# A change to a kernel

A Trainium2 kernel in raw Bass. Each change is traced through the code before it is run; then its result is given, and at the end why.

## The inputs

From the reference program:

~~~python
kernel_name = 'mk_conv_preact_d2_conv_nchw64_r2_781dd5'
~~~

The reference program's inputs, by name, type and shape:

~~~text
x: float32 [8, 32, 128, 128]
L0_conv_w_x_r: float32 [32, 32, 16]
L0_conv_w_x_i: float32 [32, 32, 16]
L0_conv_w_y_r: float32 [32, 32, 16]
L0_conv_w_y_i: float32 [32, 32, 16]
L0_conv_mix_w: float32 [32, 32]
L0_conv_mix_b: float32 [32]
L1_conv_w_om: float32 [27, 32, 3, 3]
L1_conv_b_om: float32 [27]
L1_conv_weight: float32 [32, 32, 3, 3]
L1_conv_bias: float32 [32]
~~~

## The kernel

This version passes the check below. Parts that the changes do not touch are left out, as marked.

~~~python
import itertools
import concourse.bass as bass
from concourse import mybir
from contextlib import ExitStack
fp32 = mybir.dt.float32
fp16 = mybir.dt.float16
i32 = mybir.dt.int32
u32 = mybir.dt.uint32
ALU = mybir.AluOpType
ACT = mybir.ActivationFunctionType
AX = mybir.AxisListType
C = 32
H = W = 128
IPG = 4
P = IPG * C
HW = H * W
MODES = 16
KS = 3
TAPS = KS * KS
REACH = 2
NSH = 2 * REACH + 1
TILE_R, TILE_C = 2, 4
WIN_R, WIN_C = TILE_R + 2 * REACH, TILE_C + KS - 1 + 2 * REACH
REG = WIN_R * WIN_C
HALF = P // 2
TOP, LEFT = 3, 4
PADR = TOP + H + TOP
PADC = LEFT + W + LEFT
NT = W // TILE_C
NTP = NT // 2
NPAIR = H // TILE_R
NSET = NPAIR + 1
PX = TILE_R * W
OMC = 3 * TAPS
OMG = IPG * C
SQ = NSH * NSH
BLK = 32
QUADS = P // BLK
ROWS = KS * TILE_R
PB = ROWS * IPG
ROUNDS = KS
RPX = PB * BLK
EPX = PB * NTP
# ... lines 44 to 52 stand in the diff
TCH = 4
TPC = NTP // TCH
BN_EPS = 1e-5
XCH = 512
NXC = HW // XCH
# ... lines 58 to 64 stand in the diff
    with ctx:
        def sb(name, shape, dt=fp32):
            return ctx.enter_context(nc.sbuf_tensor(name, shape, dt))
        def pb(name, shape, dt=fp32):
            return ctx.enter_context(nc.psum_tensor(name, shape, dt))
        def sem(name):
            return ctx.enter_context(nc.semaphore(name))
        x1_d = nc.dram_tensor("x1_scratch", (g_count * P, HW), fp32, kind="Internal").ap()
        xh_d = nc.dram_tensor("xh_scratch", (g_count * P, PADR * PADC), fp32, kind="Internal").ap()
        xt_d = nc.dram_tensor("xt_scratch", (g_count * IPG * HW, C), fp32, kind="Internal").ap()
        AW = SLOT * TAPC
# ... lines 76 to 91 stand in the diff
        wsp = sb("wsp", [C, 4, C * MODES])
        mwb = sb("mwb", [P, P])
        mixb_s = sb("mixb_s", [P, 1])
        wom = sb("wom", [KS * C, KS, C])
        bom_s = sb("bom_s", [OMG, 1])
        wc = sb("wc", [P, TAPS, 2 * C])
        bias_s = sb("bias_s", [P, 1])
        perm_s = sb("perm_s", [P, 3 * KS * PB])
        sel_s = sb("sel_s", [P, TILE_R * KS, HALF])
        cols_s = sb("cols_s", [P, 4 + NSH])
# ... lines 102 to 110 left out
        xx = sb("xx", [P, 2, 2, H])
        wm = sb("wm", [P, 2, P])
        zero = sb("zero", [P, TOP * PADC])
        win = sb("win", [P, 2, XHR, PADC])
# ... lines 115 to 124 stand in the diff
        at = [0]
        def take(rows, n, dt=fp32):
            t = big[0:rows, at[0]:at[0] + n]
            at[0] += n
# ... lines 129 to 153 left out
        g_vT = take(KS * C, KS * W)
        g_out = take(C, W)
# ... lines 156 to 165 stand in the diff
        blocks_ld = sem("blocks_ld")
        x_ld = [[sem(f"x_ld{g}_{i}") for i in range(LOADS)] for g in range(g_count)]
# ... lines 168 to 187 left out
        norm1 = sem("norm1")
        xh_done = sem("xh_done")
# ... lines 190 to 196 stand in the diff
        om_act = sem("om_act")
        omT_done = sem("omT_done")
        sub_done = sem("sub_done")
        reach_done = sem("reach_done")
        msk_done = sem("msk_done")
        abs_done = sem("abs_done")
        lin_done = sem("lin_done")
        hats_done = sem("hats_done")
        prod_done = sem("prod_done")
        pt_done = sem("pt_done")
        e_done = sem("e_done")
        e_act = sem("e_act")
        e_dve = sem("e_dve")
        strips_done = sem("strips_done")
        t_done = sem("t_done")
        xt_done = sem("xt_done")
        v_done = sem("v_done")
# ... lines 214 to 219 stand in the diff
        flag_set = sem("flag_set")
        g_const = sem("g_const")
# ... lines 222 to 229 left out
        g_gather = [[sem(f"g_gather{i}_{m}") for m in range(4)] for i in range(images)]
# ... lines 231 to 234 left out
        SETS = g_count * NSET
        LOADROWS = H // LOADS
        LOADCH = NXC // LOADS
# ... lines 238 to 282 stand in the diff
            def load_images(g):
                xg = x[g * IPG:(g + 1) * IPG].rearrange("b c h w -> (b c) (h w)")
                for i in range(LOADS):
                    lo, hi = i * LOADROWS * W, (i + 1) * LOADROWS * W
# ... lines 287 to 315 left out
            for g in range(g_count):
                for i in range(LOADS):
                    lo, hi = i * LOADROWS * W, (i + 1) * LOADROWS * W
                    sp.wait_ge(x1_done, g * NXC + (i + 1) * LOADCH)
                    sp.dma_start(x1_d[g * P:(g + 1) * P, lo:hi], X[g][:, lo:hi]).then_inc(x1_st, 16)
# ... lines 321 to 327 left out
            sp.wait_ge(x1_st, 16 * LOADS * g_count)
            for q in range(2):
# ... lines 330 to 374 stand in the diff
            far = sp.value_load(flag_i[0:1, 0:1], min_val=0, max_val=1)
            with sp.If(far > 0):
                sp.dma_start(g_tab, gtab).then_inc(g_const, 16)
                sp.dma_start(g_bom, bom.rearrange("m o -> o m").to_broadcast([P, OMC])).then_inc(g_const, 16)
# ... lines 379 to 392 left out
                for i in range(images):
                    m = g_sem[i // IPG]
                    at0 = (i % IPG) * H
                    with sp.Fori(0, H) as y:
# ... lines 397 to 399 left out
                        sp.dma_start(g_x1, x1_d[i * C:(i + 1) * C, bass.ds(y * W, W)]).then_inc(m["load"], 16)
                        sp.wait_ge(m["out"], y + (at0 + 1))
                        sp.nop(nofuse=True)
                        sp.dma_start(out[i * C:(i + 1) * C, bass.ds(y * W, W)], g_out).then_inc(m["store"], 16)
# ... lines 404 to 406 left out
        def _(pool):
            for t in (mwb[:, :], wom[:, :, :], bom_s[:, :], zero[:, :], stg[:, :, :, :],
                      reach[:, :], wc[:, :, :], prod[:, :, :, :]):
# ... lines 410 to 460 stand in the diff
            with pool.If(far > 0):
# ... lines 462 to 476 left out
        def _(act):
# ... lines 478 to 485 left out
            def normalize(g, j, q):
                nc.scalar.activation(
# ... lines 488 to 490 left out
                    ACT.Identity, bias=col1[:, g, 7:8], scale=col1[:, g, 6:7]).then_inc(xh_done, 1)
            for g in range(g_count):
                deviation(g, 1)
                act.wait_ge(norm1, g + 1)
                first = 0
                if g == 0:
                    for q in range(2):
                        normalize(g, 0, q)
                    first = 1
                with act.Fori(first, N_XH // 2) as j:
                    for q in range(2):
                        act.wait_ge(xh_st[q], (j + g * (N_XH // 2)) * 16)
# ... lines 503 to 564 stand in the diff
            with act.If(far > 0):
                for i in range(images):
                    m = g_sem[i // IPG]
                    at0 = (i % IPG) * H
                    with act.Fori(0, H) as y:
                        act.wait_ge(m["own"], y * OWN + (at0 * OWN + 1))
                        nc.scalar.activation(g_mask, g_om[:, 2 * TAPS:OMC], ACT.Sigmoid).then_inc(m["act"], 1)
        @block.vector
        def _(dve):
            own = [0]
# ... lines 575 to 638 left out
            for g in range(g_count):
                with dve.Fori(0, NXC // 2) as j:
                    for q in range(2):
# ... lines 642 to 649 left out
                        last.then_inc(x1_rows, 1)
                        dve.wait_ge(x1_rows, k + (g * NXC + 1))
                        nc.vector.bn_stats(stats[:, bass.ds(k, 1), :].rearrange("p a b -> p (a b)"),
                                           X[g][:, bass.ds(j * (2 * XCH) + q * XCH, XCH)]).then_inc(x1_done, 1)
# ... lines 654 to 659 left out
                nc.vector.scalar_tensor_tensor(out=col1[:, g, 7:8], in0=mv[:, g, 0:1], scalar=-1.0,
# ... lines 661 to 713 stand in the diff
            dve.wait_ge(reach_row, 1)
            link(nc.vector.tensor_reduce(flag[:, 0:1], pM[0:1, 0:P], AX.X, ALU.max))
            link(nc.vector.tensor_scalar(flag[:, 1:2], flag[:, 0:1], float(REACH), None, ALU.is_gt))
# ... lines 717 to 719 left out
            with dve.If(far > 0):
                dve.wait_ge(g_const, 64)
                for g in range(g_count):
                    with dve.Fori(0, H) as r:
                        dve.wait_ge(g_row_T, r + (g * H + 1))
                        nc.vector.tensor_copy(g_rowT, pM[:, 0:P]).then_inc(g_row_copied, 1)
# ... lines 726 to 781 left out
                            dve.sem_inc(m["own"], 1)
# ... lines 783 to 788 left out
        def _(pe):
# ... lines 790 to 839 left out
            for g in range(g_count):
# ... lines 841 to 843 left out
                last = mm(pR[:, g:g + 1], mwb[:, :], col1[:, g, 2:3], start=True, stop=True)
# ... lines 845 to 848 left out
            for g in range(g_count):
                first = 0
                if g == 0:
                    for q in range(2):
                        mix(g, 0, q)
                    first = 1
                with pe.Fori(first, NXC // 2) as j:
                    for q in range(2):
# ... lines 857 to 910 stand in the diff
                pe.wait_ge(om_act, n + 1)
                o = pM[:, 0:3 * KS * PB].rearrange("p (f m b) -> p f m b", f=3 * KS, m=ROWS)
                place_of = perm_s[:, :].rearrange("p (f m b) -> p f m b", f=3 * KS, m=ROWS)
                for i, m0, m1 in FILLS:
# ... lines 915 to 965 stand in the diff
            pe.wait_ge(flag_set, 1)
            far = pe.value_load(flag_i[0:1, 0:1], min_val=0, max_val=1)
            with pe.If(far > 0):
                pe.wait_ge(g_const, 64)
                for g in range(g_count):
                    with pe.Fori(0, H) as r:
                        pe.wait_ge(g_row_ld, (r + (g * H + 1)) * 16)
                        nc.tensor.transpose(pM[:, 0:P], g_row, ident[:, :]).then_inc(g_row_T, 1)
# ... lines 974 to 1012 left out
    for f, kx, m, b in itertools.product(range(3), range(KS), range(ROWS), range(IPG)):
# ... lines 1014 to 1016 left out
    for u, sy, sx, i, kx in itertools.product(range(QUADS), range(NSH), range(NSH), range(TILE_R), range(KS)):
# ... lines 1018 to 1029 left out
    order = list(range(0, 2 * TAPS, 2)) + list(range(1, 2 * TAPS, 2)) + list(range(2 * TAPS, 3 * TAPS))
# ... lines 1031 to 1050 left out
~~~

## The check

Each version is built for the chip and then run in the instruction-level simulator with its race detector on. The run must end, and the outputs must be finite and agree with the reference within bounds. A version can fail by a data race, a semaphore race, a deadlock, NaN or inf, wrong values, a read of memory that it has not written, or a refusal by the build. The simulator fills memory that was never written with NaN and refuses most reads of bytes that still belong to an earlier tile.

## Change 1, to the kernel above

~~~diff
--- before.py
+++ after.py
@@ -44,9 +44,11 @@
 SLOT = IPG * NTP
 TAPC = KS * TILE_C * ROWS
 VROW = NT * KS * TILE_C
-VGROUPS = [(0, 5), (5, 10), (10, 16)]
-NG = len(VGROUPS)
 PRE = ROWS // 2
+HTP = NTP // 2
+HSLOT = IPG * HTP
+UNIT = ROWS * HSLOT
+ROUND_OF = (((0, 0), (0, 1)), ((0, 2), (1, 0)), ((1, 1), (1, 2)))
 PLACES = ((1, 0), (0, 0), (0, 1), (0, 2), (1, 2), (1, 1))
 FILLS = ((0, 1, 4), (1, 4, 6), (1, 0, 1))
 RING = 4
@@ -58,7 +60,6 @@
 RPC = XCH // W
 LOADS = 8
 XHR = 8
-UNROLL = 2
 def build(nc, g_count, x, wxr, wxi, wyr, wyi, mixt, mixb, womt, bom, wct, biasc,
           dft, inv, ident_d, perm, sel, cols, gtab, out):
     ctx = ExitStack()
@@ -76,16 +77,18 @@
         VW = ROWS * VROW
         UW = 2 * KS * PB * NSH
         OMW = IPG * TILE_R * PADC
-        sizes = [AW, AW, VW, VW, NTP * P, NTP * P, 2 * RPX, UW, RING * UW, 2 * OMW, 2 * NTP * P]
+        sizes = [AW, VW, NTP * P, KS * RPX, UW, RING * UW, OMW, NTP * P]
         big = sb("big", [P, max(2 * HW, sum(sizes))])
         areas = [big[:, sum(sizes[:i]):sum(sizes[:i + 1])] for i in range(len(sizes))]
         X = [big[:, g * HW:(g + 1) * HW] for g in range(g_count)]
-        A, VS, XT = areas[0:2], areas[2:4], areas[4:6]
-        PT = areas[6].rearrange("p (s n) -> p s n", s=2)
-        U = areas[7]
-        HT = areas[8].rearrange("p (f s n) -> p f s n", f=2 * KS, s=RING)
-        wino = areas[9].rearrange("p (s b r x) -> p s b r x", s=2, b=IPG, r=TILE_R)
-        strips = areas[10].rearrange("p (s t h x) -> p s t h x", s=2, t=NTP, h=2)
+        A = areas[0].rearrange("p (n k) -> p n k", n=SLOT)
+        VS = areas[1].rearrange("p (m k x) -> p m k x", m=ROWS, k=KS)
+        XT = areas[2]
+        PT = areas[3].rearrange("p (s n) -> p s n", s=KS)
+        U = areas[4]
+        HT = areas[5].rearrange("p (f s n) -> p f s n", f=2 * KS, s=RING)
+        wino = areas[6].rearrange("p (b r x) -> p b r x", b=IPG, r=TILE_R)
+        strips = areas[7].rearrange("p (t h x) -> p t h x", t=NTP, h=2)
         ident = sb("ident", [P, P])
         dft_s = sb("dft_s", [H, 2 * MODES])
         inv_s = sb("inv_s", [2 * MODES, H])
@@ -115,10 +118,11 @@
         stg = win
         x1r = sb("x1r", [P, 2, TILE_R, W])
         outs = sb("outs", [P, 2, TILE_R, W])
+        begun = sb("begun", [P, 2, 2, W])
         om_s = sb("om_s", [P, PX])
         msk = sb("msk", [P, 2, KS * PB])
         reach = sb("reach", [P, 2 * KS * PB])
-        prod = sb("prod", [P, 2, PB, BLK])
+        prod = sb("prod", [P, KS, PB, BLK])
         flag = sb("flag", [1, 2])
         flag_i = sb("flag_i", [1, 1], i32)
         rmax = sb("rmax", [P, 1])
@@ -156,10 +160,11 @@
         pE = pb("pE", [P, QUADS * 512])
         pD = [pE[:, i * 512:(i + 1) * 512] for i in range(2)]
         pH = [pE[:, i * 512:(i + 1) * 512] for i in range(2, 4)]
-        pV = [pb(f"pV{i}", [P, 512]) for i in range(2)]
-        pMR = pb("pMR", [P, 2 * 512])
-        pM, pR = pMR[:, 0:512], pMR[:, 512:1024]
-        pO = pMR[:, :].rearrange("p (r n) -> p r n", r=2)[:, :, PX:PX + W]
+        pVV = pb("pVV", [P, 2 * 512])
+        pV = [pVV[:, i * 512:(i + 1) * 512] for i in range(2)]
+        pO = pVV[:, :].rearrange("p (r n) -> p r n", r=2)
+        pM = pb("pM", [P, 512])
+        pR = pb("pR", [P, 512])
         ident_ld = sem("ident_ld")
         const_ld = sem("const_ld")
         zeroed = sem("zeroed")
@@ -190,7 +195,7 @@
         xh_st = [sem(f"xh_st{i}") for i in range(2)]
         pad_st = sem("pad_st")
         win_ld = [sem(f"win_ld{i}") for i in range(2)]
-        wino_ld = [sem(f"wino_ld{i}") for i in range(2)]
+        wino_ld = sem("wino_ld")
         x1_ld = [sem(f"x1_ld{i}") for i in range(2)]
         out_st = [sem(f"out_st{i}") for i in range(2)]
         om_done = sem("om_done")
@@ -214,6 +219,7 @@
         v_act = sem("v_act")
         v_dve = sem("v_dve")
         conv_done = sem("conv_done")
+        conv_read = sem("conv_read")
         out_ready = sem("out_ready")
         reach_col = sem("reach_col")
         reach_row = sem("reach_row")
@@ -238,45 +244,43 @@
         def wait(eng, s, v):
             if not (isinstance(v, int) and v <= 0):
                 eng.wait_ge(s, v)
-        def outs_before(c, g, q=None):
-            if q is None:
-                return c - g
-            return (c - q) - (2 * g if q == 0 else 0)
-        def steps(eng, step, unroll):
-            def stages(N):
-                live = [0 <= N + k < SETS for k in (0, -1, -3, 3, 2, 1, -2)]
-                live[2] = live[2] and (N - 3) % NSET < NPAIR
-                live[6] = live[6] and (N - 2) % NSET < NPAIR
-                return live
+        def of_parity(n, g, q, skipped):
+            return (n - q) - 2 * sum(1 for k in range(2) if (k * NSET + skipped) % 2 == q and
+                                     (k < g or (k == g and skipped == 0)))
+        def steps(eng, step, unroll, apart=False):
             def peeled(first, end):
                 for N in range(first, end):
-                    step(N, N % RING, stages(N), lambda n: divmod(n, NSET))
-            peeled(-3, 5)
-            for g in range(g_count):
-                first, loops = g * NSET + 5, (NSET - 6) // RING * (RING // unroll)
+                    step(N, N % RING, {k: 0 <= N + k < SETS for k in range(-1, 4)}, lambda n: divmod(n, NSET))
+            def looped(first, end, g):
+                loops = (end - first) // unroll
                 with eng.Fori(0, loops) as j:
                     for u in range(unroll):
-                        step(j * unroll + (first + u), (first + u) % RING, [True] * 7,
+                        step(j * unroll + (first + u), (first + u) % RING, {k: True for k in range(-1, 4)},
                              lambda n, g=g: (g, n - g * NSET))
-                peeled(first + loops * unroll, (g + 1) * NSET + 5 if g + 1 < g_count else SETS + 2)
-        def convolved(c, place):
-            if isinstance(c, int):
-                return len([k for k in range(c + 1) if k % NSET < NPAIR])
-            return outs_before(c, place(c)[0]) + 1
-        def evacuate(q, gi, h):
-            t0, t1 = VGROUPS[gi]
-            dst = VS[q].rearrange("p (n x) -> p n x", x=W)[:, :, (h * NTP + t0) * TILE_C:(h * NTP + t1) * TILE_C]
-            return dst, pV[h][:, 0:(t1 - t0) * TAPC].rearrange("p (n x) -> p n x", n=ROWS * KS)
-        def expanded(q, r, h):
-            src = pE[:, h * 1024:(h + 1) * 1024].rearrange("p (a n) -> p a n", a=2)[:, :, 0:EPX]
-            dst = A[q].rearrange("p (n r a m) -> p r a n m", n=SLOT, r=ROUNDS, a=QUADS)
-            return dst[:, r, 2 * h:2 * h + 2], src.rearrange("p a (m n) -> p a n m", n=SLOT)
-        def tiles_of(q, h):
-            w = win[:, q, 0:WIN_R, LEFT - KS + h * NTP * TILE_C:LEFT - KS + h * NTP * TILE_C + WIN_C]
-            return bass.AP(w.tensor, w.offset, [w.ap[0], [TILE_C, NTP], [PADC, WIN_R], [1, WIN_C]])
-        def rounds(on, N, r, ahead):
-            k, rn = divmod(r + ahead, ROUNDS)
-            return (N + k, k, rn) if on[(0, 5)[k]] else None
+                return first + loops * unroll
+            at = -3
+            for g in range(g_count if apart else 1):
+                peeled(at, g * NSET + 5)
+                at = looped(g * NSET + 5, ((g + 1) * NSET if apart else SETS) - 3, g)
+            peeled(at, SETS + 1)
+        def evacuate(k, h):
+            x = (h * NTP + k * TPC) * TILE_C
+            dst = VS.rearrange("p m k x -> p (m k) x")[:, :, x:x + TPC * TILE_C]
+            return dst, pV[h][:, 0:TPC * TAPC].rearrange("p (n x) -> p n x", n=ROWS * KS)
+        def unit_of(j, c, a0):
+            half, kx = ROUND_OF[j][c]
+            dst = A[:, half * HSLOT:(half + 1) * HSLOT, kx * TILE_C * ROWS + a0 * ROWS:kx * TILE_C * ROWS + (a0 + 2) * ROWS]
+            src = pE[:, a0 * 512:(a0 + 2) * 512].rearrange("p (a n) -> p a n", a=2)[:, :, c * UNIT:(c + 1) * UNIT]
+            return dst.rearrange("p n (a m) -> p a n m", a=2), src.rearrange("p a (m n) -> p a n m", m=ROWS)
+        def both_units(j, a0):
+            (d0, s0), (d1, s1) = unit_of(j, 0, a0), unit_of(j, 1, a0)
+            dst = bass.AP(d0.tensor, d0.offset, [d0.ap[0], [d1.offset - d0.offset, 2], *d0.ap[1:]])
+            src = bass.AP(s0.tensor, s0.offset, [s0.ap[0], [s1.offset - s0.offset, 2], *s0.ap[1:]])
+            return dst, src
+        def tiles_of(q, h, half):
+            x = LEFT - KS + (h * NTP + half * HTP) * TILE_C
+            w = win[:, q, 0:WIN_R, x:x + WIN_C]
+            return bass.AP(w.tensor, w.offset, [w.ap[0], [TILE_C, HTP], [PADC, WIN_R], [1, WIN_C]])
         block = ctx.enter_context(nc.Block())
         @block.sync
         def _(sp):
@@ -330,45 +334,43 @@
                 sp.wait_ge(xh_st[q], 16 * (N_XH // 2) * g_count)
             def load_window(n, q, place):
                 g, local = place(n)
-                wait(sp, strips_done, n - 1)
+                wait(sp, strips_done, (n - 1) * 2)
                 sp.nop(nofuse=True)
                 sp.dma_start(win[:, q, 0:WIN_R, :].rearrange("p a b -> p (a b)"),
                              xh_d[g * P:(g + 1) * P, bass.ds(local * (TILE_R * PADC), WIN_R * PADC)]) \
                     .then_inc(win_ld[q], 16)
-            def load_rows(n, q, place):
+            def load_rows(n, place):
                 g, local = place(n)
                 src = local * (TILE_R * PADC)
-                wait(sp, om_done, n - 1)
+                wait(sp, om_done, n)
                 sp.nop(nofuse=True)
                 for ky in range(KS):
                     rows = xh_d[g * P:(g + 1) * P, bass.ds(src + (TOP - 1 + ky) * PADC, TILE_R * PADC)]
-                    sp.dma_start(wino[ky * C:(ky + 1) * C, q, :, :, :].rearrange("c b r x -> c b (r x)"),
-                                 rows.rearrange("(b c) n -> c b n", b=IPG)).then_inc(wino_ld[q], 16)
-            def halves_of(t, g, local, h):
-                return t[g * P:(g + 1) * P, bass.ds(local * PX + h * W, W)].rearrange("(r p) n -> p r n", r=2)
+                    sp.dma_start(wino[ky * C:(ky + 1) * C, :, :, :].rearrange("c b r x -> c b (r x)"),
+                                 rows.rearrange("(b c) n -> c b n", b=IPG)).then_inc(wino_ld, 16)
+            def halves_of(t, g, pair, i):
+                return t[g * P:(g + 1) * P, bass.ds(pair * PX + i * W, W)].rearrange("(r p) n -> p r n", r=2)
             def step(N, s, on, place):
                 q = s % 2
-                if isinstance(N, int) and N == -3:
-                    load_rows(0, 0, place)
-                if not isinstance(N, int) or N + 4 < SETS:
-                    load_rows(N + 4, q, place)
-                if on[5]:
+                if on[1]:
                     load_window(N + 1, 1 - q, place)
-                if on[6]:
-                    g, local = place(N - 2)
-                    wait(sp, out_ready, outs_before(N - 2, g) - 1)
+                g, local = place(N)
+                if on[0] and not (isinstance(local, int) and local == NPAIR):
+                    wait(sp, conv_read, N - 1)
                     sp.nop(nofuse=True)
-                    for h in range(TILE_R):
-                        sp.dma_start(x1r[h * HALF:(h + 1) * HALF, q, :, :], halves_of(x1_d, g, local, h)) \
+                    for i in range(TILE_R):
+                        sp.dma_start(x1r[i * HALF:(i + 1) * HALF, q, :, :], halves_of(x1_d, g, local, i)) \
                             .then_inc(x1_ld[q], 16)
-                if on[2]:
-                    g, local = place(N - 3)
-                    sp.wait_ge(out_ready, outs_before(N - 3, g) + 1)
+                g, local = place(N - 1)
+                if on[-1] and not (isinstance(local, int) and local == 0):
+                    sp.wait_ge(out_ready, N - 1 - g)
                     sp.nop(nofuse=True)
-                    for h in range(TILE_R):
-                        sp.dma_start(halves_of(out, g, local, h), outs[h * HALF:(h + 1) * HALF, 1 - q, :, :]) \
+                    for i in range(TILE_R):
+                        sp.dma_start(halves_of(out, g, local - 1, i), outs[i * HALF:(i + 1) * HALF, 1 - q, :, :]) \
                             .then_inc(out_st[1 - q], 16)
-            steps(sp, step, UNROLL)
+                if on[3]:
+                    load_rows(N + 3, place)
+            steps(sp, step, 2, True)
             for q in range(2):
                 sp.wait_ge(out_st[q], 16 * NPAIR * g_count)
             sp.wait_ge(flag_set, 1)
@@ -410,51 +412,52 @@
                 last = nc.gpsimd.memset(t, 0.0)
             last.then_inc(zeroed, 1)
             ring = HT[:, :, :, :].rearrange("p f s n -> p f (s n)")
-            def product(n, kx, buf, first, end, at):
-                m = end - first
-                hy = ring[:, kx, first * NSH:end * NSH].rearrange("p (m s o) -> p m s o", s=NSH, o=1)
-                hx = ring[:, KS + kx, first * NSH:end * NSH].rearrange("p (m o s) -> p m o s", s=NSH, o=1)
-                shape = [P, m, NSH, NSH]
-                return nc.gpsimd.tensor_tensor(
-                    prod[:, buf, at:at + m, 0:SQ].rearrange("p m (a b) -> p m a b", a=NSH),
-                    hy.to_broadcast(shape), hx.to_broadcast(shape), ALU.mult)
+            def product(n, slot, kx):
+                if kx == 0:
+                    pool.wait_ge(hats_done, n + 1)
+                wait(pool, pt_done, (n - 1) * KS + (kx + 1))
+                pool.nop(nofuse=True)
+                end = slot * PB + PB // 2
+                parts = [(end - PB, end, 0)] if slot else [(RING * PB - PB // 2, RING * PB, 0), (0, end, PB // 2)]
+                for first, last, at in parts:
+                    m = last - first
+                    hy = ring[:, kx, first * NSH:last * NSH].rearrange("p (m s o) -> p m s o", s=NSH, o=1)
+                    hx = ring[:, KS + kx, first * NSH:last * NSH].rearrange("p (m o s) -> p m o s", s=NSH, o=1)
+                    shape = [P, m, NSH, NSH]
+                    made = nc.gpsimd.tensor_tensor(
+                        prod[:, kx, at:at + m, 0:SQ].rearrange("p m (a b) -> p m a b", a=NSH),
+                        hy.to_broadcast(shape), hx.to_broadcast(shape), ALU.mult)
+                made.then_inc(prod_done, 1)
+            def cut_tiles(n, q, half):
+                if half == 0:
+                    pool.wait_ge(win_ld[q], (n - q) * 8 + 16)
+                wait(pool, t_done, (n - 1) * TCH + 2 * half + 2)
+                pool.nop(nofuse=True)
+                for h in range(2):
+                    last = nc.gpsimd.tensor_copy(
+                        strips[:, half * HTP:(half + 1) * HTP, h, 0:REG].rearrange("p t (r x) -> p t r x", r=WIN_R),
+                        tiles_of(q, h, half))
+                last.then_inc(strips_done, 1)
             pool.wait_ge(x1_st, 16 * LOADS * g_count)
             pool.wait_ge(xh_done, N_XH * g_count)
-            nc.gpsimd.memset(strips[:, :, :, :, REG:HALF], 0.0)
+            nc.gpsimd.memset(strips[:, :, :, REG:HALF], 0.0)
             nc.gpsimd.memset(HT[:, :, RING - 1, :], 0.0)
             def step(N, s, on, place):
-                for r in range(ROUNDS):
-                    ahead = rounds(on, N, r, 2)
-                    if ahead:
-                        n, k, rn = ahead
-                        if rn == 0:
-                            pool.wait_ge(hats_done, n + 1)
-                        wait(pool, pt_done, n * ROUNDS + (rn - 1))
-                        pool.nop(nofuse=True)
-                        slot, buf = (s + k) % RING, (s + k + rn) % 2
-                        old, new = (slot * ROWS - PRE) * IPG, slot * PB
-                        if slot:
-                            product(n, rn, buf, old, old + PB, 0).then_inc(prod_done, 1)
-                        else:
-                            product(n, rn, buf, RING * PB - PB // 2, RING * PB, 0)
-                            product(n, rn, buf, 0, PB // 2, PB // 2).then_inc(prod_done, 1)
-                    if on[5] and r == 2:
-                        pool.wait_ge(win_ld[1 - s % 2], (N + 1 - (1 - s % 2)) * 8 + 16)
-                        wait(pool, t_done, N * TCH)
-                        pool.nop(nofuse=True)
-                        for h in range(2):
-                            last = nc.gpsimd.tensor_copy(
-                                strips[:, 1 - s % 2, :, h, 0:REG].rearrange("p t (r x) -> p t r x", r=WIN_R),
-                                tiles_of(1 - s % 2, h))
-                        last.then_inc(strips_done, 1)
-                    if on[4] and r == 2:
-                        pool.wait_ge(lin_done, N + 3)
-                        pool.wait_ge(msk_done, N + 3)
-                        pool.nop(nofuse=True)
-                        hy = HT[:, 0:KS, (s + 2) % RING, :].rearrange("p f (m k) -> p f m k", k=NSH)
-                        m = msk[:, s % 2, :].rearrange("p (f m o) -> p f m o", f=KS, o=1)
-                        nc.gpsimd.tensor_tensor(hy, hy, m.to_broadcast([P, KS, PB, NSH]),
-                                                ALU.mult).then_inc(hats_done, 1)
+                if on[1]:
+                    cut_tiles(N + 1, 1 - s % 2, 0)
+                    product(N + 1, (s + 1) % RING, 0)
+                    cut_tiles(N + 1, 1 - s % 2, 1)
+                    product(N + 1, (s + 1) % RING, 1)
+                if on[2]:
+                    pool.wait_ge(lin_done, N + 3)
+                    pool.wait_ge(msk_done, N + 3)
+                    pool.nop(nofuse=True)
+                    hy = HT[:, 0:KS, (s + 2) % RING, :].rearrange("p f (m k) -> p f m k", k=NSH)
+                    m = msk[:, s % 2, :].rearrange("p (f m o) -> p f m o", f=KS, o=1)
+                    nc.gpsimd.tensor_tensor(hy, hy, m.to_broadcast([P, KS, PB, NSH]),
+                                            ALU.mult).then_inc(hats_done, 1)
+                if on[1]:
+                    product(N + 1, (s + 1) % RING, 2)
             steps(pool, step, RING)
             pool.wait_ge(flag_set, 1)
             far = pool.value_load(flag_i[0:1, 0:1], min_val=0, max_val=1)
@@ -503,62 +506,56 @@
                         normalize(g, j, q)
             act.wait_ge(x1_st, 16 * LOADS * g_count)
             act.wait_ge(blocks_ld, 16 * NBLOCK)
+            def samples(n, k):
+                act.wait_ge(v_done, n * TCH + (k + 1))
+                nc.scalar.activation(*evacuate(k, 0), ACT.Copy).then_inc(v_act, 1)
+            def table(n, j):
+                act.wait_ge(e_done, n * ROUNDS + (j + 1))
+                nc.scalar.activation(*unit_of(j, 0, 0), ACT.Copy)
+                nc.scalar.activation(*unit_of(j, 1, 0), ACT.Copy).then_inc(e_act, 1)
+            def turned(n, k):
+                act.wait_ge(t_done, n * TCH + (k + 1))
+                nc.scalar.activation(XT[:, k * 512:(k + 1) * 512], pR[:, :], ACT.Copy).then_inc(xt_done, 1)
             def step(N, s, on, place):
-                q = s % 2
-                def samples(gi):
-                    act.wait_ge(v_done, (N - 1) * NG + (gi + 1))
-                    if gi == 0:
-                        wait(act, conv_done, convolved(N - 3, place))
-                    nc.scalar.activation(*evacuate(1 - q, gi, 0), ACT.Copy).then_inc(v_act, 1)
-                def turned(k):
-                    act.wait_ge(t_done, N * TCH + (k + 1))
-                    if k == 0:
-                        wait(act, v_done, (N - 1) * NG)
-                    nc.scalar.activation(XT[q][:, k * 512:(k + 1) * 512], pR[:, :], ACT.Copy).then_inc(xt_done, 1)
-                for r in range(ROUNDS):
-                    if on[0]:
-                        act.wait_ge(e_done, N * ROUNDS + (r + 1))
-                        if r == 0:
-                            wait(act, v_done, (N - 1) * NG)
-                        nc.scalar.activation(*expanded(q, r, 0), ACT.Copy).then_inc(e_act, 1)
-                    if r == 0:
-                        if on[1]:
-                            samples(0)
-                        if on[4]:
-                            act.wait_ge(sub_done, N + 3)
-                            nc.scalar.activation(U, U, ACT.Abs).then_inc(abs_done, 1)
-                        if on[0]:
-                            turned(0)
-                    if r == 1:
-                        if on[0]:
-                            turned(1)
-                        if on[3]:
-                            act.wait_ge(om_done, N + 4)
-                            wait(act, omT_done, N + 3)
-                            nc.scalar.activation(
-                                om_s[:, :].rearrange("p (i j t) -> p i j t", i=TILE_R, t=NT),
-                                pM[:, 0:PX].rearrange("p (i t j) -> p i j t", i=TILE_R, t=NT),
-                                ACT.Identity, bias=bom_s[:, 0:1]).then_inc(om_act, 1)
-                        if on[1]:
-                            samples(1)
-                        if on[4]:
-                            act.wait_ge(abs_done, N + 3)
-                            wait(act, prod_done, N * ROUNDS)
-                            nc.scalar.activation(HT[:, :, (s + 2) % RING, :],
-                                                 U.rearrange("p (f n) -> p f n", f=2 * KS), ACT.Relu,
-                                                 bias=cols_s[:, 1:2], scale=-1.0).then_inc(lin_done, 1)
-                        if on[0]:
-                            turned(2)
-                    if r == 2:
-                        if on[3]:
-                            act.wait_ge(omT_done, N + 4)
-                            wait(act, hats_done, N + 2)
-                            nc.scalar.activation(msk[:, 1 - q, :], pM[:, 2 * KS * PB:3 * KS * PB],
-                                                 ACT.Sigmoid).then_inc(msk_done, 1)
-                        if on[0]:
-                            turned(3)
-                        if on[1]:
-                            samples(2)
+                if on[-1]:
+                    samples(N - 1, 2)
+                if on[0]:
+                    table(N, 0)
+                    turned(N, 2)
+                if on[-1]:
+                    samples(N - 1, 3)
+                if on[2]:
+                    act.wait_ge(sub_done, N + 3)
+                    nc.scalar.activation(U, U, ACT.Abs).then_inc(abs_done, 1)
+                if on[0]:
+                    turned(N, 3)
+                    table(N, 1)
+                if on[2]:
+                    act.wait_ge(abs_done, N + 3)
+                    wait(act, prod_done, N * KS)
+                    nc.scalar.activation(HT[:, :, (s + 2) % RING, :],
+                                         U.rearrange("p (f n) -> p f n", f=2 * KS), ACT.Relu,
+                                         bias=cols_s[:, 1:2], scale=-1.0).then_inc(lin_done, 1)
+                if on[3]:
+                    act.wait_ge(om_done, N + 4)
+                    nc.scalar.activation(
+                        om_s[:, :].rearrange("p (i j t) -> p i j t", i=TILE_R, t=NT),
+                        pM[:, 0:PX].rearrange("p (i t j) -> p i j t", i=TILE_R, t=NT),
+                        ACT.Identity, bias=bom_s[:, 0:1]).then_inc(om_act, 1)
+                if on[0]:
+                    samples(N, 0)
+                    table(N, 2)
+                if on[1]:
+                    turned(N + 1, 0)
+                if on[0]:
+                    samples(N, 1)
+                if on[1]:
+                    turned(N + 1, 1)
+                if on[3]:
+                    act.wait_ge(omT_done, N + 4)
+                    wait(act, hats_done, N + 2)
+                    nc.scalar.activation(msk[:, 1 - s % 2, :], pM[:, 2 * KS * PB:3 * KS * PB],
+                                         ACT.Sigmoid).then_inc(msk_done, 1)
             steps(act, step, RING)
             act.wait_ge(flag_set, 1)
             far = act.value_load(flag_i[0:1, 0:1], min_val=0, max_val=1)
@@ -661,53 +658,69 @@
                                                in1=col1[:, g, 6:7], op0=ALU.mult, op1=ALU.mult).then_inc(norm1, 1)
             dve.wait_ge(x1_st, 16 * LOADS * g_count)
             dve.wait_ge(xh_done, N_XH * g_count)
-            def turn(n, rn, buf):
-                dve.wait_ge(prod_done, n * ROUNDS + (rn + 1))
-                wait(dve, e_done, n * ROUNDS + (rn - 1))
-                nc.vector.transpose(PT[:, buf, :], prod[:, buf, :, :].rearrange("p m k -> p (m k)")) \
+            def samples(n, k):
+                dve.wait_ge(v_done, n * TCH + (k + 1))
+                nc.vector.tensor_copy(*evacuate(k, 1)).then_inc(v_dve, 1)
+            def table(n, j):
+                dve.wait_ge(e_done, n * ROUNDS + (j + 1))
+                nc.vector.tensor_copy(*both_units(j, 2)).then_inc(e_dve, 1)
+            def turn(n, kx):
+                dve.wait_ge(prod_done, n * KS + (kx + 1))
+                wait(dve, e_done, (n - 1) * ROUNDS + (2, 3, 3)[kx])
+                nc.vector.transpose(PT[:, kx, :], prod[:, kx, :, :].rearrange("p m k -> p (m k)")) \
                     .then_inc(pt_done, 1)
+            def output(n, q, place):
+                g, local = place(n)
+                first = isinstance(local, int) and local == 0
+                last = isinstance(local, int) and local == NPAIR
+                dve.wait_ge(conv_done, n + 1)
+                if not first:
+                    wait(dve, out_st[q], of_parity(n, g, q, 0) * 16)
+                    nc.vector.scalar_tensor_tensor(out=outs[:, q, :, :], in0=pO[:, :, W:2 * W],
+                                                   scalar=bias_s[:, 0:1], in1=begun[:, 1 - q, :, :],
+                                                   op0=ALU.add, op1=ALU.add).then_inc(out_ready, 1)
+                if not last:
+                    dve.wait_ge(x1_ld[q], of_parity(n, g, q, NPAIR) * 16 + 32)
+                    nc.vector.tensor_tensor(begun[:, q, :, :], pO[:, :, 0:W], x1r[:, q, :, :], ALU.add) \
+                        .then_inc(conv_read, 1)
+                else:
+                    dve.wait_ge(out_ready, n - g)
+                    dve.sem_inc(conv_read, 1)
             def step(N, s, on, place):
-                q = s % 2
-                for r in range(ROUNDS):
-                    ahead = rounds(on, N, r, 1)
-                    if ahead:
-                        n, k, rn = ahead
-                        turn(n, rn, (s + k + rn) % 2)
-                    if on[0]:
-                        dve.wait_ge(e_done, N * ROUNDS + (r + 1))
-                        if r == 0:
-                            wait(dve, v_done, (N - 1) * NG)
-                        nc.vector.tensor_copy(*expanded(q, r, 1)).then_inc(e_dve, 1)
-                    if on[2] and r == 0:
-                        g, _ = place(N - 3)
-                        c = 1 - q
-                        dve.wait_ge(conv_done, outs_before(N - 3, g) + 1)
-                        dve.wait_ge(x1_ld[c], outs_before(N - 3, g, c) * 16 + 32)
-                        m = outs_before(N - 3, g, c) * 16
-                        if not (isinstance(m, int) and m == 0):
-                            dve.wait_ge(out_st[c], m)
-                        nc.vector.scalar_tensor_tensor(out=outs[:, c, :, :], in0=pO,
-                                                       scalar=bias_s[:, 0:1], in1=x1r[:, c, :, :],
-                                                       op0=ALU.add, op1=ALU.add).then_inc(out_ready, 1)
-                    if on[1]:
-                        dve.wait_ge(v_done, (N - 1) * NG + (r + 1))
-                        if r == 0:
-                            wait(dve, conv_done, convolved(N - 3, place))
-                        nc.vector.tensor_copy(*evacuate(1 - q, r, 1)).then_inc(v_dve, 1)
-                    if on[4] and r == 1:
-                        dve.wait_ge(abs_done, N + 3)
-                        nc.vector.tensor_tensor(reach[:, :], U.rearrange("p (m k) -> p m k", k=NSH)[:, :, REACH],
-                                                reach[:, :], ALU.max).then_inc(reach_done, 1)
-                    if on[3] and r == 2:
-                        dve.wait_ge(msk_done, N + 4)
-                        wait(dve, lin_done, N + 3)
-                        wait(dve, reach_done, N + 3)
-                        off = pM[:, 0:2 * KS * PB].rearrange("p (m o) -> p m o", o=1)
-                        shape = [P, 2 * KS * PB, NSH]
-                        grid = cols_s[:, 4:4 + NSH].rearrange("p (a k) -> p a k", a=1)
-                        nc.vector.tensor_tensor(U.rearrange("p (m k) -> p m k", k=NSH), off.to_broadcast(shape),
-                                                grid.to_broadcast(shape), ALU.subtract).then_inc(sub_done, 1)
-            steps(dve, step, UNROLL)
+                if on[-1]:
+                    samples(N - 1, 2)
+                if on[2]:
+                    dve.wait_ge(msk_done, N + 3)
+                    wait(dve, lin_done, N + 2)
+                    wait(dve, reach_done, N + 2)
+                    off = pM[:, 0:2 * KS * PB].rearrange("p (m o) -> p m o", o=1)
+                    shape = [P, 2 * KS * PB, NSH]
+                    grid = cols_s[:, 4:4 + NSH].rearrange("p (a k) -> p a k", a=1)
+                    nc.vector.tensor_tensor(U.rearrange("p (m k) -> p m k", k=NSH), off.to_broadcast(shape),
+                                            grid.to_broadcast(shape), ALU.subtract).then_inc(sub_done, 1)
+                if on[0]:
+                    turn(N, 2)
+                    table(N, 0)
+                if on[-1]:
+                    samples(N - 1, 3)
+                if on[0]:
+                    table(N, 1)
+                if on[-1]:
+                    output(N - 1, 1 - s % 2, place)
+                if on[1]:
+                    turn(N + 1, 0)
+                if on[2]:
+                    dve.wait_ge(abs_done, N + 3)
+                    nc.vector.tensor_tensor(reach[:, :], U.rearrange("p (m k) -> p m k", k=NSH)[:, :, REACH],
+                                            reach[:, :], ALU.max).then_inc(reach_done, 1)
+                if on[0]:
+                    samples(N, 0)
+                    table(N, 2)
+                if on[1]:
+                    turn(N + 1, 1)
+                if on[0]:
+                    samples(N, 1)
+            steps(dve, step, 2, True)
             dve.wait_ge(reach_done, SETS)
             link(nc.vector.tensor_reduce(rmax[:, :], reach[:, :], AX.X, ALU.max))
             nc.vector.tensor_tensor(rmax[:, :], rmax[:, :], cols_s[:, 2:3], ALU.min).then_inc(reach_col, 1)
@@ -857,54 +870,55 @@
                         pe.wait_ge(x1_rows, j * 2 + (g * NXC + q - 1))
                         mix(g, j, q)
             pe.wait_ge(blocks_ld, 16 * NBLOCK)
-            def spread(n, rn, buf):
-                pe.wait_ge(pt_done, n * ROUNDS + (rn + 1))
-                wait(pe, e_act, n * ROUNDS + rn)
-                wait(pe, e_dve, n * ROUNDS + rn)
-                for i2 in range(TILE_R):
-                    for h, u in itertools.product(range(2), range(QUADS)):
-                        part = slice(u * BLK, (u + 1) * BLK)
-                        src = PT[part, buf, :].rearrange("p (m b t) -> p m b t", m=ROWS, b=IPG)
-                        o = pE[h * HALF:(h + 1) * HALF, u * 512:u * 512 + EPX] \
-                            .rearrange("p (m b t) -> p m b t", m=ROWS, b=IPG)
-                        last = mm(o[:, i2::TILE_R], sel_s[part, i2 * KS + rn, :],
-                                  src[:, i2::TILE_R, :, h * NTP:(h + 1) * NTP], start=True, stop=True)
+            def spread(n, j):
+                pe.wait_ge(pt_done, n * KS + (2, 3, 3)[j])
+                wait(pe, e_act, n * ROUNDS + j)
+                wait(pe, e_dve, n * ROUNDS + j)
+                for c, (half, kx) in enumerate(ROUND_OF[j]):
+                    for i2 in range(TILE_R):
+                        for h, u in itertools.product(range(2), range(QUADS)):
+                            part = slice(u * BLK, (u + 1) * BLK)
+                            t0 = h * NTP + half * HTP
+                            src = PT[part, kx, :].rearrange("p (m b t) -> p m b t", m=ROWS, b=IPG)
+                            o = pE[h * HALF:(h + 1) * HALF, u * 512 + c * UNIT:u * 512 + (c + 1) * UNIT] \
+                                .rearrange("p (m b t) -> p m b t", m=ROWS, b=IPG)
+                            last = mm(o[:, i2::TILE_R], sel_s[part, i2 * KS + kx, :],
+                                      src[:, i2::TILE_R, :, t0:t0 + HTP], start=True, stop=True)
                 last.then_inc(e_done, 1)
-            def gather(n, q, gi):
-                if gi == 0:
-                    pe.wait_ge(e_act, n * ROUNDS + ROUNDS)
-                    pe.wait_ge(e_dve, n * ROUNDS + ROUNDS)
-                    pe.wait_ge(xt_done, n * TCH + TCH)
-                wait(pe, v_act, n * NG + gi)
-                wait(pe, v_dve, n * NG + gi)
+            def gather(n, k):
+                half = k // 2
+                pe.wait_ge(e_act, n * ROUNDS + 2 + half)
+                pe.wait_ge(e_dve, n * ROUNDS + 2 + half)
+                pe.wait_ge(xt_done, n * TCH + (k + 1))
+                if k == 0:
+                    wait(pe, conv_read, n)
+                wait(pe, v_act, n * TCH + k)
+                wait(pe, v_dve, n * TCH + k)
                 pe.nop(nofuse=True)
-                t0, t1 = VGROUPS[gi]
-                for t in range(t0, t1):
-                    x = slice((t - t0) * TILE_C, (t - t0 + 1) * TILE_C)
+                for t in range(TPC):
                     for b, h in itertools.product(range(IPG), range(2)):
                         part = slice(h * HALF, h * HALF + REG)
-                        at = (b * NTP + t) * TAPC
-                        o = pV[h][b * C:(b + 1) * C, 0:(t1 - t0) * TAPC]                             .rearrange("p (m k x) -> p k x m", m=ROWS, k=KS)
-                        last = mm(o[:, :, x, :],
-                                  XT[q][part, t * P + b * C:t * P + (b + 1) * C],
-                                  A[q][part, at:at + TAPC], start=True, stop=True)
+                        at = half * HSLOT + b * HTP + k % 2 * TPC + t
+                        o = pV[h][b * C:(b + 1) * C, 0:TPC * TAPC].rearrange("p (m k x) -> p k x m", m=ROWS, k=KS)
+                        x = (k * TPC + t) * P + b * C
+                        last = mm(o[:, :, t * TILE_C:(t + 1) * TILE_C, :], XT[part, x:x + C], A[part, at, :],
+                                  start=True, stop=True)
                 last.then_inc(v_done, 1)
-            def turn_rows(n, q, k):
+            def turn_rows(n, k):
                 wait(pe, xt_done, n * TCH + k)
-                if k == 0:
-                    pe.wait_ge(strips_done, n + 1)
+                pe.wait_ge(strips_done, n * 2 + (k // 2 + 1))
                 for u in range(TPC):
                     last = nc.tensor.transpose(pR[:, u * P:(u + 1) * P],
-                                               strips[:, q, k * TPC + u, :, :].rearrange("p h x -> p (h x)"),
+                                               strips[:, k * TPC + u, :, :].rearrange("p h x -> p (h x)"),
                                                ident[:, :])
                 last.then_inc(t_done, 1)
-            def offsets(n, q):
+            def offsets(n):
                 wait(pe, sub_done, n)
-                pe.wait_ge(wino_ld[q], (n - q) * (8 * KS) + 16 * KS)
+                pe.wait_ge(wino_ld, n * (16 * KS) + 16 * KS)
                 for kx in range(KS):
                     x0 = LEFT - 1 + kx
                     for b in range(IPG):
-                        last = mm(pM[b * C:(b + 1) * C, 0:PX], wom[:, kx, :], wino[0:KS * C, q, b, :, x0:x0 + W],
+                        last = mm(pM[b * C:(b + 1) * C, 0:PX], wom[:, kx, :], wino[0:KS * C, b, :, x0:x0 + W],
                                   start=(kx == 0), stop=(kx == KS - 1))
                 last.then_inc(om_done, 1)
             def turn_offsets(n):
@@ -915,51 +929,55 @@
                     last = mm(o[:, :, m0:m1], om_s[:, i * W:(i + 1) * W], place_of[:, :, m0:m1],
                               start=True, stop=True)
                 last.then_inc(omT_done, 1)
-            def convolve(c, q):
+            def convolve(n):
+                pe.wait_ge(v_act, n * TCH + TCH)
+                pe.wait_ge(v_dve, n * TCH + TCH)
                 pe.nop(nofuse=True)
-                for k, (ky, kx) in enumerate(itertools.product(range(KS), range(KS))):
-                    for i, r in itertools.product(range(TILE_R), range(2)):
-                        at = PLACES.index((i, ky))
-                        own = at < PRE
-                        m = at + PRE if own else at - PRE
-                        src = VS[q if own else 1 - q].rearrange("p (m k x) -> p m k x", m=ROWS, k=KS)
-                        part = slice(r * HALF, (r + 1) * HALF)
-                        last = mm(pO[i * HALF:(i + 1) * HALF, r, :], wc[part, k, :], src[part, m, kx, :], start=(k == 0), stop=(k == TAPS - 1))
+                rows = [[m for m in PLACES[:PRE] + PLACES[PRE:] if m[0] == i] for i in range(TILE_R)]
+                for turn in range(KS):
+                    for kx in range(KS):
+                        for i, r, o in itertools.product(range(TILE_R), range(2), range(2)):
+                            mine = [PLACES.index(p) for p in rows[i]]
+                            ahead = [p for p in mine if p < PRE]
+                            behind = [p for p in mine if p >= PRE]
+                            order = ahead + behind if i == 0 else behind + ahead
+                            at = order[turn]
+                            same = ahead if at < PRE else behind
+                            m = at + PRE if at < PRE else at - PRE
+                            part = slice(r * HALF, (r + 1) * HALF)
+                            c = 0 if at < PRE else W
+                            to = (i * 2 + o) * C
+                            last = mm(pV[r][to:to + C, c:c + W],
+                                      wc[part, PLACES[at][1] * KS + kx, o * C:(o + 1) * C], VS[part, m, kx, :],
+                                      start=(at == same[0] and kx == 0), stop=(at == same[-1] and kx == KS - 1))
                 last.then_inc(conv_done, 1)
             def step(N, s, on, place):
-                q = s % 2
-                done = convolved(N - 3, place)
-                if on[0]:
-                    spread(N, 0, q)
-                if on[2]:
-                    pe.wait_ge(v_act, (N - 1) * NG)
-                    pe.wait_ge(v_dve, (N - 1) * NG)
-                    wait(pe, sub_done, min(N + 3, SETS) if isinstance(N, int) else N + 3)
-                    wait(pe, xt_done, min(N, SETS) * TCH if isinstance(N, int) else N * TCH)
-                    wait(pe, out_ready, done - 1)
-                    convolve(N - 3, 1 - q)
+                if on[-1]:
+                    gather(N - 1, 2)
+                if on[0]:
+                    spread(N, 0)
+                    turn_rows(N, 2)
+                if on[-1]:
+                    gather(N - 1, 3)
+                if on[0]:
+                    turn_rows(N, 3)
+                    spread(N, 1)
+                if on[-1]:
+                    convolve(N - 1)
+                if on[3]:
+                    offsets(N + 3)
+                if on[0]:
+                    gather(N, 0)
+                    spread(N, 2)
                 if on[1]:
-                    gather(N - 1, 1 - q, 0)
-                if on[0]:
-                    wait(pe, out_ready, done)
-                    turn_rows(N, q, 0)
-                    spread(N, 1, 1 - q)
-                    turn_rows(N, q, 1)
-                if on[3]:
-                    wait(pe, out_ready, done)
-                    offsets(N + 3, 1 - q)
+                    turn_rows(N + 1, 0)
+                if on[0]:
+                    gather(N, 1)
                 if on[1]:
-                    gather(N - 1, 1 - q, 1)
-                if on[0]:
-                    turn_rows(N, q, 2)
-                    spread(N, 2, q)
+                    turn_rows(N + 1, 1)
                 if on[3]:
                     turn_offsets(N + 3)
-                if on[0]:
-                    turn_rows(N, q, 3)
-                if on[1]:
-                    gather(N - 1, 1 - q, 2)
-            steps(pe, step, UNROLL)
+            steps(pe, step, 1)
             pe.wait_ge(reach_col, 1)
             pe.wait_ge(out_ready, NPAIR * g_count)
             nc.tensor.transpose(pM[0:1, 0:P], rmax[:, :], ident[:, :]).then_inc(reach_row, 1)
~~~

### Trace

1. The diff in order.
- Constants: `VGROUPS`, `NG` and `UNROLL` go. `HTP`=8, `HSLOT`=32, `UNIT`=192 and `ROUND_OF` arrive.
- `big` areas: A, VS, XT, wino and strips become single; PT gets 3 slots.
- SBUF: `begun` is added, `prod` gets 3 slots.
- PSUM: `pVV` has 2 banks and carries pV and pO; `pM` and `pR` have one each.
- Semaphores: one `wino_ld`, new `conv_read`.
- Helpers: `steps`, `of_parity`, `evacuate`, `unit_of`, `both_units`, `tiles_of`.
- SP, Pool, ACT, DVE and PE steps are reordered; `convolve(n)` works per set.

2. Space. The areas sum to 4608+2304+2048+2304+720+2880+1088+2048 = 18000 floats, under 2*HW = 32768, so `big` keeps its size. `begun` adds 2048 bytes and `prod` 3072, a small growth. PSUM is 4+2+1+1 = 8 banks, exactly full.

3. Does the loop splitting skip or repeat a set? NSET=65, SETS=130. For SP and DVE: peeled -3..4, looped 5..60 (28 trips of 2), peeled 61..69, looped 70..125, peeled 126..130. Their code uses only s%2, right for first=5 and first=70. Pool and ACT: 30 trips of 4 cover 5..124, then 125..130. PE loops 5..126 and uses no s. The largest looped N+3 is 129, so `True` is honest. Each set is covered once.

4. Is the single A overwritten while read? `table(N,0)` writes half 0, kx 0 and 1, after `spread(N,0)`, which PE issues after `gather(N-1,2)`; half 0 is last read by `gather(N-1,1)`. `table(N,1)` touches half 1 only after `spread(N,1)`, behind `gather(N-1,3)`. `gather(N,0)` waits for e_act and e_dve at 3N+2, giving half 0 all three kx; k=2 waits 3N+3. The Trainium skill's TensorE page states that matmuls complete in program order, so each closes.

5. XT and strips. `turned(N+1,0)` waits for `turn_rows(N+1,0)`, issued after `gather(N,0)`; k=1, 2, 3 likewise follow the gather of the same k one set earlier. `cut_tiles(n,q,0)` waits t_done (n-1)*4+2, half 1 waits (n-1)*4+4. PE waits strips_done 2n+1 or 2n+2. A window load of n waits 2(n-1), the cuts of n-2. No slot is reused early.

6. PT and prod. Rounds read kx {0,1}, {2,0}, {1,2}. Last reads are rounds 1, 2, 2, matching `(2, 3, 3)[kx]` counts in `turn`; spread needs 2, 3, 3 turns, also matching. `product` waits pt_done (n-1)*3+kx+1. At n=0 all reduce to zero or less and are skipped. The pad columns 25..31 of all three prod slots come from the initial memset of `prod[:, :, :, :]`. HT slot reuse: lin for set N+2 waits prod_done 3N, the products of set N-1, the last readers of the slot.

7. PSUM shapes. A unit is 6*4*8=192 columns, two are 384, under 512. In spread, row tile u writes bank u. ACT reads banks 0 and 1, DVE 2 and 3, and the next round waits both. The gather writes 288 columns with row tile h in bank pV[h]; convolve also keeps row half r in pV[r], so different row tiles never share a bank.

8. Do the two accumulation regions of convolve clear each other? For i=0, mine=[1,2,3], ahead=[1,2], behind=[3]: region 0:W starts at place 1 and ends at place 2, then W:2W starts at 3. For i=1 the order is [4,5,0]: W:2W first, then 0:W. Each quadrant has one open group at a time. By the Trainium skill's PSUM page a later `first_mm` clears bits, not data, so the finished region survives.

9. Does the pairing give the same pair? Formerly own places used m=at+PRE of set c and the others m=at-PRE of set c+1. Now set n puts own places in 0:W, added to x1 in `begun[q]`, and the others in W:2W, added to `begun[1-q]` from n-1. SP stores pair local-1. Local 0 skips the finish and local 64 skips the start. Channels `to=(i*2+o)*C` match the 64-row halves and weight columns o*C.

10. Is pO read while gather refills pV? `gather(n,0)` waits conv_read n, after both DVE reads. On the last local set, `dve.wait_ge(out_ready, n - g)` gives 64 at n=64 and 128 at n=129 before `sem_inc`. The prior conv_read increment has already landed, since conv_done 65 required conv_read 64. That same chain orders begun's write at n-1 before its read at n, so there is no unsynchronised DVE read-after-write.

11. Parity counts. out_st: n=2 gives 0, n=4 gives 32, n=67 gives (66-2)*16=1024, which is 32 stores of 32; n=129 gives 2016, 63 stores. The final wait 2048 equals 64 stores per parity. x1_ld at n=66: (66-2)*16+32=1024+32, skipping set 64. Exact.

12. pM and U. Was the removed `omT_done` wait protecting om_s? ACT's msk in step N-1 waits omT_done N+3 before the om write of step N. `sub` waits msk_done N+3, so ACT and DVE do not read pM together; `offsets(N+3)` waits sub_done N+3. U is reused after lin_done and reach_done N+2. wino reload waits om_done n, and wino_ld is 48 per set.

13. Is there a cycle? In a middle step: PE's `offsets(N+3)` needs SP's rows, which follow the store of set N-1, which needs `output(N-1)` and so `convolve(N-1)`, placed before offsets. DVE reaches output after `table(N,1)`, whose spread is earlier on PE. `turn(N,2)` needs the product made by Pool at step N-1. Pool's second cut needs `turn_rows(N,3)`, and PE needs no later Pool work before it. ACT order matches PE order. At N=-1, product(0) needs hats(0) from step -2; at N=130 only set 129 drains. No cycle.

14. Operands. `both_units` gives four free dims 2,2,32,6, with second-unit offsets 24, 2256, 24 into A and 192 in pE. The skill's SBUF page speaks of a 4-D layout beside the channel count, so it fits. `tiles_of` ends at column 135 of 136. The finish has one PSUM tensor input. Left-out lines might use removed names; nothing printed shows that.

15. Weighing. No fault was found. The riskiest access is gather refilling the banks that held the convolution, closed by `wait(pe, conv_read, n)`; second is the four-dimensional DVE copy. The forecast is a pass.

Verdict before the run: it passes the check (chance of passing: 85 in 100).

### Result

The version passed the check. It also gave the right result on a Trainium2 chip.

## Why change 1 passed

A near version failed with a data race:

~~~text
RaceCondition: Single-core race (core 0)
WRITE(begun) without proper synchronization with prior op READ(begun) which is DVE instruction #541, but this WRITE is only synchronized with DVE instructions through #539.
[cut]
~~~

From that version to this one:

~~~diff
--- before.py
+++ after.py
@@ -119,5 +119,5 @@
         x1r = sb("x1r", [P, 2, TILE_R, W])
         outs = sb("outs", [P, 2, TILE_R, W])
-        begun = sb("begun", [P, 2, W])
+        begun = sb("begun", [P, 2, 2, W])
         om_s = sb("om_s", [P, PX])
         msk = sb("msk", [P, 2, KS * PB])
@@ -678,9 +678,9 @@
                     wait(dve, out_st[q], of_parity(n, g, q, 0) * 16)
                     nc.vector.scalar_tensor_tensor(out=outs[:, q, :, :], in0=pO[:, :, W:2 * W],
-                                                   scalar=bias_s[:, 0:1], in1=begun[:, :, :],
+                                                   scalar=bias_s[:, 0:1], in1=begun[:, 1 - q, :, :],
                                                    op0=ALU.add, op1=ALU.add).then_inc(out_ready, 1)
                 if not last:
                     dve.wait_ge(x1_ld[q], of_parity(n, g, q, NPAIR) * 16 + 32)
-                    nc.vector.tensor_tensor(begun[:, :, :], pO[:, :, 0:W], x1r[:, q, :, :], ALU.add) \
+                    nc.vector.tensor_tensor(begun[:, q, :, :], pO[:, :, 0:W], x1r[:, q, :, :], ALU.add) \
                         .then_inc(conv_read, 1)
                 else:
~~~

Between the first and the last local set of a group, `output(n, ...)` finishes the previous pair by reading `begun`, then stores the current pair's first part into `begun`. Both are DVE instructions, and only a wait on `x1_ld[q]`, a DMA semaphore, stands between them. It proves nothing about the DVE read.

The near version used one buffer, `in1=begun[:, :, :]`, then wrote `begun[:, :, :]`. The message names the unordered pair by kind: the write was synchronized with DVE only through #539, while the read is #541. The pair is likely the two instructions of one call, since the message gives the write no id. The deciding rule comes from the message: DVE program order did not count as ordering this write after this read.

Here the read takes `begun[:, 1 - q, :, :]` and the write takes `begun[:, q, :, :]`, which are disjoint bytes. Slot `1 - q` is written again in call n+1, behind `dve.wait_ge(conv_done, n + 1)` with n one larger. That convolution follows `gather`, whose `wait(pe, conv_read, n)` demands the increment made after the read of call n. At the last local set, `dve.wait_ge(out_ready, n - g)` precedes `sem_inc`, so that read is covered too. The same chain orders each write before its read one call later. Whether the near version harms a chip was not run.

The trace in hindsight. The forecast was right. Step 10 carried most of it: `wait(pe, conv_read, n)` and the `out_ready` wait protect the PSUM refill and order the write of `begun` before its later read. It never asked about the opposite order, the read of `begun` before the next write. Step 9 named `begun[q]` and `begun[1-q]` but gave no reason for two slots, and that is the near version's fault. Step 14 left open whether left-out lines use removed names; the build and run settle that, and also that the four-free-dimension copy is accepted.

To carry over. When a change carries a partial result in SBUF from one iteration to the next on one engine, and one instruction reads the old value while another writes the new one, check the read of the old value against the write of the new one as well as the write against its later read; use separate slots, with their reuse ordered as here, or put a wait that covers the read or an explicit drain between the two.
